# A change to a kernel

A Trainium2 kernel in raw Bass. Each change is traced through the code before it is run; then its result is given, and at the end why.

## The inputs

From the reference program:

~~~python
kernel_name = 'mk_vit_tower_d1_tok_img1024_r4_5ddfb6'
~~~

The reference program's inputs, by name, type and shape:

~~~text
x: float32 [128, 3, 224, 224]
L0_tok_W: float32 [256, 768]
L0_tok_b: float32 [256]
L0_attn_w_lqkv: float32 [128, 384]
L0_attn_b_lqkv: float32 [384]
L0_attn_w_gqkv: float32 [128, 384]
L0_attn_b_gqkv: float32 [384]
L0_attn_w_comp: float32 [1024, 256]
L0_attn_b_comp: float32 [256]
L0_attn_w_lproj: float32 [128, 128]
L0_attn_b_lproj: float32 [128]
L0_attn_w_gproj: float32 [128, 128]
L0_attn_b_gproj: float32 [128]
L0_attn_w_gate: float32 [256, 2]
L0_attn_b_gate: float32 [2]
L0_ffn_w_gate: float32 [1024, 256]
L0_ffn_w_up: float32 [1024, 256]
L0_ffn_w_down: float32 [256, 1024]
~~~

## The kernel

This version passes the check below. Parts that the changes do not touch are left out, as marked.

~~~python
from contextlib import ExitStack
import concourse.bass as bass
from concourse import mybir
F32 = mybir.dt.float32
BF16 = mybir.dt.bfloat16
I16 = mybir.dt.int16
ALU = mybir.AluOpType
ACT = mybir.ActivationFunctionType
AX_X = mybir.AxisListType.X
P = 128
IMAGES, CHANNELS, SIDE, PATCH = 128, 3, 224, 16
TOK = (SIDE // PATCH) ** 2
E = 256
LD = E // 2
KP = CHANNELS * PATCH * PATCH // P
HEADS, HD = 8, 16
R = 4
GI = 4
GT = GI * TOK
NG = IMAGES // GI
TP = 112
NT = GT // TP
# ... lines 23 to 28 left out
HALF = INNER // 2
NK = INNER // P
PARTS = 3
# ... lines 32 to 40 left out
OW = LD + 2
SLOTS = GI + 1
# ... lines 43 to 45 left out
PIECES = tuple(2 if s == GLOBAL else 3 for s in range(SLOTS))
D_BANKS = sum(PIECES)
BATCHES = ((0, 3), (3, NT))
EARLY = 3
EMBED_BANK = (4, 5, 6, 6, 5, 6, 6)
O_BANK = (0, 1, 0, 1, 0, 2, 3)
MOMENTS = 4
# ... lines 53 to 72 stand in the diff
def chunks(s):
    return 0 if s >= SLOTS else G_CHUNKS if s == GLOBAL else CHUNKS
def score_bank_uses():
    uses = [("c", 0, c) for c in range(CHUNKS)]
    for s in range(SLOTS):
# ... lines 78 to 80 left out
USE = {u: k for k, u in enumerate(score_bank_uses())}
S_BANKS = len(USE)
def build(nc, a, out):
    ctx = ExitStack()
    with ctx:
        def sb(name, shape, dt):
            return ctx.enter_context(nc.sbuf_tensor(name, shape, dt))
        def sem(name):
            return ctx.enter_context(nc.semaphore(name))
        w_tok = sb("w_tok", [P, KP, E], F32)
        b_tok = sb("b_tok", [TP, E], F32)
# ... lines 92 to 96 left out
        b_c = sb("b_c", [P, 1], F32)
        w_o = sb("w_o", [P, 2, OW], F32)
        w_gate = sb("w_gate", [P, 2, 2], F32)
# ... lines 100 to 105 stand in the diff
        w_mean = sb("w_mean", [P, 3], F32)
        w_scale = sb("w_scale", [P, 3], F32)
        w_inv = sb("w_inv", [P, 3], F32)
# ... lines 109 to 120 left out
        xt = sb("xt", [P, KP, GT], F32)
# ... lines 122 to 151 left out
        aot = sb("aot", [P, GT], F32)
        gaot = sb("gaot", [P, GT], F32)
        pr = sb("pr", [TP, NT, 2, OW], F32)
# ... lines 155 to 158 left out
        h2 = sb("h2", [TP, NT, E], F32)
# ... lines 160 to 170 left out
        sg = sb("sg", [TP, 2, HALF], F32)
        prod = sb("prod", [TP, 2, INNER], F32)
        pq = sb("pq", [TP, 4, 6], F32)
        p16 = sb("p16", [TP, 2, INNER], I16)
        ptt = sb("ptt", [P, 2, NK, TP], BF16)
        res = sb("res", [TP, 2, E], F32)
# ... lines 177 to 180 left out
        bank = [ctx.enter_context(nc.psum_tensor(f"bank{i}", [P, 512], F32)) for i in range(8)]
        S = {n: sem(n) for n in (*ONCE, *(n for names in EACH_GROUP.values() for n in names))}
# ... lines 183 to 207 left out
        def _(sp):
# ... lines 209 to 232 left out
            def feed_forward(g, more):
                for t in range(NT):
                    if more and t == 3:
                        spread_pair(g + 1, 0)
                    if more and t == 5:
                        spread_global(g + 1)
                    if more and t == 6:
                        spread_pair(g + 1, 1)
                    sp.wait_ge(S["res_ready"], at(g, NT, t + 1))
                    sp.dma_start(o_dram[g, t * TP:(t + 1) * TP, :], res[:, t % 2, :]
                                 ).then_inc(S[f"out{t % 2}"], 16)
# ... lines 244 to 253 left out
        def _(pe):
            for n in EACH_GROUP["tensor"]:
                pe.sem_inc(S[n], 1)
            mm = pe.matmul
            def setup():
                pe.wait_ge(S["consts"], PARTS)
                pe.wait_ge(S["ones_set"], 1)
                pe.wait_ge(S["w_in"], 16 * len(SETUP))
                for j in range(2):
                    m = mm(bank[0][:, 2 * j:2 * j + 2], w_ot[:, j, :], w_gate[:, j, :], start=True, stop=True)
                m.then_inc(S["wo_ps"], 1)
                pe.wait_ge(S["ocb"], 1)
                for j in range(2):
                    m = mm(bank[1][0:TP, 0:2], b_ocb[:, j, :], w_gate[:, j, :], start=(j == 0), stop=(j == 1))
                m.then_inc(S["bo_ps"], 1)
                for j in range(3):
                    pe.wait_ge(S["raw_sum"], j + 1)
                    mm(bank[1 + j][:, 0:1], ones[:, :], w_sum[:, j:j + 1], start=True, stop=True).then_inc(S["tot_ps"], 1)
            def embed(g, t):
                if t == 0:
                    pe.wait_ge(S["x_in"], at(g, 16, 16))
                else:
# ... lines 276 to 284 stand in the diff
                pe.wait_ge(S["ln1t_ready"], at(g, NT, t))
                for k in range(2):
                    m = pe.transpose(bank[7][:, k * TP:(k + 1) * TP], ln1[:, t % 2, k * P:(k + 1) * P],
                                     id_f[0:TP, 0:TP])
                m.then_inc(S["ln1t_ps"], 1)
            def project_qk(g, n):
                i, pair = n % 2, n // 2
                if n == 0:
                    pe.wait_ge(S["ln1t_ready"], at(g, NT, -(-PAIR // TP)))
                    pe.wait_ge(S["h_ready"], at(g, NT, NT))
                else:
                    pe.wait_ge(S["rest_ready"], at(g, 4, n))
                    if n == 2:
                        pe.wait_ge(S["gv_ready"], at(g, 1, 1))
                mm(bank[6][:, 0:PAIR], w_l[:, i * LD:(i + 1) * LD], ln1t[:, 0, pair * PAIR:(pair + 1) * PAIR],
                   start=True, stop=True).then_inc(S["qk_ps"], 1)
            def project_v(g, pair):
                if pair == 0:
                    pe.wait_ge(S["grest_ready"], at(g, 2, 2))
# ... lines 304 to 363 left out
            def turn_shifts(g, s):
                pe.wait_ge(S["mpart_ready"], at(g, SLOTS, s + 1))
# ... lines 366 to 373 left out
            def scores_t(g, s, j):
                if j == 0:
                    pe.wait_ge(S["s_read"], at(g, S_BANKS, USE["m", s] + 1))
                d = sum(PIECES[:s]) + j
                if d >= 2:
                    pe.wait_ge(S["exp_ready"], at(g, D_BANKS, d - 1))
# ... lines 380 to 386 stand in the diff
                if s == GLOBAL:
                    for p, b in enumerate(two):
                        mm(b[0:CP, 0:HEADS * CT], id_b[:, 0:CP], mask_gt[:, :, :].rearrange("p h c -> p (h c)"),
                           start=True, stop=False, skip_group_check=True)
                        c0 = (2 * j + p) * CT
                        for hd in range(HEADS):
                            o = b[0:CP, hd * CT:(hd + 1) * CT]
                            mm(o, gks[:, hd, c0:c0 + CP], gqs[:, hd, c0:c0 + CT], start=False, stop=False,
                               skip_group_check=True)
                            m = mm(o, pick[:, hd, 0:CP], mt[:, s % 2, j, CP * p:CP * p + CT],
                                   start=False, stop=True, skip_group_check=True)
                elif j < 2:
                    for i in range(4):
# ... lines 400 to 404 left out
                        mm(o, ks[:, hd, c0:c0 + K0], qs[:, hd, c0:c0 + TOK], start=False, stop=False,
                           skip_group_check=True)
                        m = mm(o, pick[:, hd, :], mt_row(s), start=False, stop=True, skip_group_check=True)
                else:
                    for hd in range(HEADS):
# ... lines 410 to 416 left out
                        m = mm(o, pick[:, hd, 0:K1], mt[:, s % 2, 1, 0:K1], start=False, stop=True,
                               skip_group_check=True)
# ... lines 419 to 461 left out
            def attention(g):
                for s in range(SLOTS):
# ... lines 464 to 479 left out
                    for j in range(3):
# ... lines 481 to 491 left out
                        if s == SLOTS - 1 and j < 2:
                            project_out(g, 0, 2 * j, 2 - j)
            def project_out(g, i, skip=0, count=NT):
                first, last = BATCHES[i]
                pe.wait_ge(S["aot_ready"], at(g, SLOTS, 3 if i == 0 else SLOTS))
# ... lines 497 to 505 stand in the diff
                turn_heads(g, SLOTS - 2)
                weigh(g, SLOTS - 1, 0)
                weigh(g, SLOTS - 1, 1)
                if more:
                    embed(g + 1, 0)
                turn_out(g, SLOTS - 1)
                if more:
                    embed(g + 1, 1)
                turn_heads(g, SLOTS - 1)
                turn_z(g, 0)
                project_out(g, 1)
                if more:
                    embed(g + 1, 2)
# ... lines 519 to 525 left out
            def up(g, t, half):
# ... lines 527 to 530 left out
                else:
                    pe.wait_ge(S["pr_ready"], at(g, NT, NT))
# ... lines 533 to 538 left out
            def turn_prod(g, t):
                pe.wait_ge(S["p16_ready"], at(g, NT, t + 1))
                if t:
                    pe.wait_ge(S["ptt_ready"], at(g, NT, t))
                b = bank[4][:, :].bitcast(BF16)
                for k in range(NK):
                    m = pe.transpose(b[:, k * TP:(k + 1) * TP], p16[:, t % 2, k * P:(k + 1) * P].bitcast(BF16),
                                     id_b[0:TP, 0:TP])
                m.then_inc(S["pt_ps"], 1)
# ... lines 548 to 554 stand in the diff
            def feed_forward(g, more):
                for t in range(NT):
                    carried = more and t + 2 < NT
                    up(g, t, 0)
                    if more and t == 0:
# ... lines 560 to 562 left out
                        embed(g + 1, EARLY)
# ... lines 564 to 566 left out
                    if t + 1 < NT and t != 2:
                        if more:
                            pe.wait_ge(S["ln1t_ready"], at(g + 1, NT, min(t + 2, NT)))
# ... lines 570 to 606 left out
                if more:
                    project_v(g + 1, 1)
                    for c in range(CHUNKS // 2, CHUNKS):
# ... lines 610 to 615 stand in the diff
                    turn_ln1(0, t - 1)
            turn_ln1(0, NT - 1)
            project_qk(0, 0)
# ... lines 619 to 625 left out
            pe.wait_ge(S["clipped"], 6)
            pe.wait_ge(S["bo_ready"], 1)
# ... lines 628 to 637 left out
        def _(act):
            for n in EACH_GROUP["scalar"]:
                act.sem_inc(S[n], 1)
            def ident(dst, src, bias=0.0, scale=1.0):
                return act.activation(dst, src, ACT.Identity, bias=bias, scale=scale)
            def setup():
                act.wait_ge(S["w_in"], 16 * len(SETUP))
                act.wait_ge(S["ones_set"], 1)
# ... lines 646 to 651 stand in the diff
                    act.wait_ge(S["v_ps"], at(g, 2, 0))
                act.copy(ln1t[:, :, t * TP:(t + 1) * TP],
                         bank[7][:, 0:2 * TP].rearrange("p (k c) -> p k c", k=2)).then_inc(S["ln1t_ready"], 1)
            def normalise1(g, t):
                act.wait_ge(S["nb1_ready"], at(g, NT, t + 1))
                act.wait_ge(S["ln1t_ps"], at(g, NT, t - 1) if t >= 1 else at(g, NT, 0))
                b = slice(t % MOMENTS, t % MOMENTS + 1)
                ident(ln1[:, t % 2, :], h[:, t, :], bias=nb1[:, b], scale=rs1[:, b]).then_inc(S["ln1_ready"], 1)
            def high_part(g, n):
# ... lines 661 to 663 left out
                ident(part[:, n, 0, :], bank[6][:, 0:PAIR], bias=b_l[:, n % 2:n % 2 + 1]).then_inc(S["hi_ready"], 1)
            def keep_values(g, pair):
                act.wait_ge(S["v_ps"], at(g, 2, pair + 1))
                if pair == 0:
                    act.wait_ge(S["av_ps"], at(g, SLOTS, 0))
                src = bank[7][:, :].rearrange("p (i j h d) -> p i j h d", i=2, j=2, h=HEADS)
                for i in range(2):
                    act.copy(va[:, 2 * pair + i, :, 0:HD], src[:, i, 0, :, :]).then_inc(S["v_ready"], 1)
# ... lines 672 to 675 left out
            def high_global(g):
# ... lines 677 to 682 left out
                act.copy(vg[:, :, :, 0:HD], bank[6][0:CP, :].rearrange("p (i h d) -> p i h d", i=GI, h=HEADS)
                         ).then_inc(S["gv_ready"], 1)
            def exps(g, s):
                if s >= 2:
                    act.wait_ge(S["av_ps"], at(g, SLOTS, s - 1))
                for j in range(PIECES[s]):
                    d = sum(PIECES[:s]) + j
                    act.wait_ge(S["st_ps"], at(g, D_BANKS, d + 1))
                    lo = 3 + 2 * (d % 2)
                    if s == GLOBAL:
                        for p in range(2):
                            c = (2 * j + p) * HEADS * CT
                            m = act.activation(pt0[0:CP, s % 2, :, :].rearrange("p h c -> p (h c)")[:, c:c + HEADS * CT],
                                               bank[lo + p][0:CP, 0:HEADS * CT], ACT.Exp, scale=HD ** -0.5)
                    elif j < 2:
                        for p in range(2):
                            hd = 4 * j + 2 * p
                            m = act.activation(pt0[:, s % 2, hd:hd + 2, :].rearrange("p h c -> p (h c)"),
                                               bank[lo + p][:, 0:PAIR], ACT.Exp, scale=HD ** -0.5)
                    else:
                        for p in range(2):
# ... lines 704 to 711 stand in the diff
                    act.wait_ge(S["tb_ps"], at(g, SLOTS, s - 1))
                act.copy(ots[:, s % 2, :, 0:TOK],
                         bank[7][:, 0:2 * TOK].rearrange("p (k c) -> p k c", k=2)).then_inc(S["ot_ready"], 1)
            def keep_heads(g, s):
                act.wait_ge(S["at_ps"], at(g, SLOTS, s + 1))
                if s == 0:
                    act.wait_ge(S["o_ps"], at(g, NT, 0))
                if s != GLOBAL:
                    m = ident(aot[:, image(s) * TOK:(image(s) + 1) * TOK], bank[2][:, 0:TOK], bias=b_l[:, 2:3])
# ... lines 721 to 724 left out
            def gate_exp(g, i):
                b = slice(*BATCHES[i])
                act.wait_ge(S["lcen_ready"], at(g, 2, i + 1))
                act.activation(lg[:, b, :], lg[:, b, :], ACT.Exp).then_inc(S["lexp_ready"], 1)
            def attention(g):
                for s in range(SLOTS + 1):
                    if s >= 2:
                        keep_heads(g, s - 2)
                    if s >= 1:
# ... lines 734 to 744 stand in the diff
                    act.wait_ge(S["up_ps"], at(g, 2 * NT, 2 * t - 2))
                act.copy(zt[:, t % 2, :, :],
                         bank[7][:, :].bitcast(I16)[:, 512:512 + 2 * TP].rearrange("p (k c) -> p k c", k=2)
                         ).then_inc(S["zt_ready"], 1)
            def silu(g, t, half):
                n = 2 * t + half
                act.wait_ge(S["up_ps"], at(g, 2 * NT, n + 1))
                if half == 0 and t in (BATCHES[0][0], BATCHES[1][0]):
                    act.wait_ge(S["au_ready"], at(g, 2, 1 if t == 0 else 2))
                act.wait_ge(S["prod_ready"], at(g, 2 * NT, n - 1) if n >= 1 else at(g, 2 * NT, 0))
                act.activation(sg[:, half, :], bank[2 * half][0:TP, :], ACT.Silu,
                               scale=au[:, 0, t:t + 1]).then_inc(S["sg_ready"], 1)
            def quantise(g, t):
                act.wait_ge(S["pf_ready"], at(g, NT, t + 1))
                if t >= 2:
                    act.wait_ge(S["pt_ps"], at(g, NT, t - 1))
                act.activation(p16[:, t % 2, :], prod[:, t % 2, :], ACT.Copy,
                               scale=pq[:, t % 4, 3:4]).then_inc(S["p16_ready"], 1)
            def quantise_ln2(g, t):
# ... lines 764 to 767 left out
                act.activation(z16[:, t % 2, :], y2[:, t, :], ACT.Copy, scale=zq[:, 3, t:t + 1]
                               ).then_inc(S["z_ready"], 1)
            def normalise2(g, t):
                if t in (BATCHES[0][0], BATCHES[1][0]):
                    act.wait_ge(S["nb2_ready"], at(g, 2, 1 if t == 0 else 2))
                if t == 0:
# ... lines 774 to 784 stand in the diff
                        silu(g, t, 1)
                        keep_ln1t(g + 1, 0)
                        keep_ln1t(g + 1, 1)
# ... lines 788 to 790 left out
                    elif t + 1 < NT:
                        keep_z(g, t + 1)
                    if t != 2 and not (more and t == 0):
                        silu(g, t, 1)
                    if t == 1:
                        for n in range(*BATCHES[1]):
                            normalise2(g, n)
                    if more and t + 2 < NT:
                        normalise1(g + 1, t + 2)
                    if t + 2 < NT and t not in (1, 2):
                        quantise_ln2(g, t + 2)
                    if more and t == 3:
                        high_part(g + 1, 0)
                    if more and t == 5:
                        high_global(g + 1)
# ... lines 806 to 816 stand in the diff
                        high_part(g + 1, 1)
                    if more and t == 4:
# ... lines 819 to 831 stand in the diff
            high_global(0)
            high_part(0, 2)
            high_part(0, 3)
            keep_values(0, 0)
# ... lines 836 to 843 stand in the diff
            for n in EACH_GROUP["vector"]:
                dve.sem_inc(S[n], 1)
            def tt(o, x0, x1, op):
                return dve.tensor_tensor(o, x0, x1, op)
            def ts(o, x0, s1, s2, op0, op1=None):
                return dve.tensor_scalar(o, x0, s1, s2, op0, op1) if op1 is not None else \
                    dve.tensor_scalar(o, x0, s1, s2, op0)
            def setup():
                dve.memset(ones[:, :], 1.0).then_inc(S["ones_set"], 1)
                dve.wait_ge(S["w_in"], 16 * len(SETUP))
                dve.wait_ge(S["wo_ps"], 1)
                dve.tensor_copy(w_o[:, :, LD:OW], bank[0][:, 0:4].rearrange("p (j c) -> p j c", j=2)
                                ).then_inc(S["wo_ready"], 1)
# ... lines 857 to 862 stand in the diff
                    dve.wait_ge(S["ffw_in"], 16 * (j + 1))
                    dve.tensor_reduce(w_sum[:, j:j + 1], w_raw, AX_X, ALU.add,
                                      apply_absolute_value=True).then_inc(S["raw_sum"], 1)
                    dve.wait_ge(S["tot_ps"], j + 1)
                    ts(w_mean[:, j:j + 1], bank[1 + j][:, 0:1], 1.0 / (E * INNER), 1e-5, ALU.mult, ALU.max
                       ).then_inc(S["scaled"], 1)
                    dve.wait_ge(S["scaled"], 3 * j + 1)
                    dve.reciprocal(w_scale[:, j:j + 1], w_mean[:, j:j + 1]).then_inc(S["scaled"], 1)
                    dve.wait_ge(S["scaled"], 3 * j + 2)
                    dve.reciprocal(w_inv[:, j:j + 1], w_scale[:, j:j + 1]).then_inc(S["scaled"], 1)
                    ts(w_raw, w_raw, w_scale[:, j:j + 1], 1.0, ALU.mult, ALU.min).then_inc(S["clipped"], 1)
                    dve.wait_ge(S["clipped"], 2 * j + 1)
                    ts(w_cl, w_raw, -1.0, None, ALU.max).then_inc(S["raw_free"], 1)
# ... lines 876 to 884 stand in the diff
            def moments1(g, t):
                dve.wait_ge(S["stats1a"], at(g, NT, t + 1))
                if t >= MOMENTS:
                    dve.wait_ge(S["ln1_ready"], at(g, NT, t - MOMENTS + 1))
                dve.memset(spare[:, t % MOMENTS:t % MOMENTS + 1], 0.0)
                dve.bn_aggr(mv1[:, t % MOMENTS, :], stat1[:, t % MOMENTS, :]).then_inc(S["stats1"], 1)
            def rest_part(g, n):
                dve.wait_ge(S["hi_ready"], at(g, 4, n + 1))
                if n >= 2:
                    dve.wait_ge(S["low_ready"], at(g, 4, n - 1))
                dve.scalar_tensor_tensor(rest[:, n % 2, :], bank[6][:, 0:PAIR], b_l[:, n % 2:n % 2 + 1],
                                         part[:, n, 0, :], ALU.add, ALU.subtract).then_inc(S["rest_ready"], 1)
            def rest_global(g):
                dve.wait_ge(S["ghi_ready"], at(g, 1, 1))
                for i in range(2):
                    dve.scalar_tensor_tensor(grest[:, i, :], bank[7][:, i * 256:i * 256 + GC], b_g[:, i:i + 1],
                                             gpart[:, i, 0, :], ALU.add, ALU.subtract).then_inc(S["grest_ready"], 1)
                for i in range(2):
                    dve.wait_ge(S["grest_ready"], at(g, 2, i + 1))
                    dve.tensor_copy(gpart[:, i, 1, :], grest[:, i, :]).then_inc(S["gmid_ready"], 1)
            def negated_max(g, s, c):
# ... lines 906 to 910 left out
                src = bank[k % 2]
# ... lines 912 to 918 left out
                dve.tensor_reduce(o, i, AX_X, ALU.max, negate=True).then_inc(S["s_read"], 1)
            def keep_shifts(g, s):
# ... lines 921 to 925 left out
                dve.tensor_copy(mt[0:PARTS * HEADS, s % 2, :, :].rearrange("p j c -> p (j c)")[:, 0:n],
                                bank[k % 2][0:PARTS * HEADS, 0:P].bitcast(BF16)[:, 0:n]).then_inc(S["s_read"], 1)
            def divide(g, s):
                dve.wait_ge(S["tb_ps"], at(g, SLOTS, s + 1))
                if s >= 2:
                    dve.wait_ge(S["at_ps"], at(g, SLOTS, s - 1))
                src = bank[2][:, :].rearrange("p (j h c) -> p j h c", j=2, h=HEADS)
                dve.reciprocal(rden[:, :, :], src[:, :, :, HD]).then_inc(S["rden_ready"], 1)
                dve.wait_ge(S["rden_ready"], at(g, SLOTS, s + 1))
                for j in range(2):
                    m = tt(ao[:, s % 2, j, :].rearrange("p (h d) -> p h d", h=HEADS), src[:, j, :, 0:HD],
                           rden[:, j, :].unsqueeze(2).to_broadcast([P, HEADS, HD]), ALU.mult)
                m.then_inc(S["ao_ready"], 1)
# ... lines 939 to 948 stand in the diff
                tt(lmax[:, b], lg[:, b, 0], lg[:, b, 1], ALU.max).then_inc(S["lmax_ready"], 1)
                dve.wait_ge(S["lmax_ready"], at(g, 2, i + 1))
                tt(lg[:, b, :], lg[:, b, :], lmax[:, b].unsqueeze(2).to_broadcast([TP, last - first, 2]), ALU.subtract
                   ).then_inc(S["lcen_ready"], 1)
            def gated_sum(g, i):
                first, last = BATCHES[i]
                b = slice(first, last)
                dve.wait_ge(S["lexp_ready"], at(g, 2, i + 1))
                tt(lsum[:, b], lg[:, b, 0], lg[:, b, 1], ALU.add).then_inc(S["lsum_ready"], 1)
                dve.wait_ge(S["lsum_ready"], at(g, 2, i + 1))
                dve.reciprocal(lmax[:, b], lsum[:, b]).then_inc(S["lrec_ready"], 1)
                dve.wait_ge(S["lrec_ready"], at(g, 2, i + 1))
# ... lines 961 to 966 stand in the diff
                                                     h[:, t, j * LD:(j + 1) * LD], ALU.mult, ALU.add)
                    m.then_inc(S["h2_ready"], 1)
                for t in range(first, last):
                    dve.wait_ge(S["h2_ready"], at(g, NT, t + 1))
                    dve.bn_stats(stat2[:, t, :], h2[:, t, :]).then_inc(S["stats2a"], 1)
                dve.wait_ge(S["stats2a"], at(g, NT, last))
                dve.memset(spare[:, MOMENTS:], 0.0)
                for t in range(first, last):
                    m = dve.bn_aggr(mv2[:, t, :], stat2[:, t, :])
                m.then_inc(S["stats2"], 1)
            def scales2(g, i):
                first, last = BATCHES[i]
# ... lines 979 to 983 left out
                dve.wait_ge(S["ymax_ready"], at(g, NT, last))
# ... lines 985 to 987 left out
                ts(au[:, 0, b], zq[:, 1, b], w_inv[0:TP, 0:1], 1.0 / QMAX, ALU.mult, ALU.mult)
                ts(au[:, 1, b], zq[:, 1, b], w_inv[0:TP, 1:2], 1.0 / QMAX, ALU.mult, ALU.mult).then_inc(S["au_ready"], 1)
                dve.wait_ge(S["yscale_ready"], at(g, 2, i + 1))
                dve.tensor_scalar(zq[:, 3, b], zq[:, 2, b], QMAX, None, ALU.mult).then_inc(S["yinv_ready"], 1)
            def product(g, t, half):
                n = 2 * t + half
                dve.wait_ge(S["sg_ready"], at(g, 2 * NT, n + 1))
                if t >= 2 and half == 0:
# ... lines 996 to 1035 stand in the diff
                    for c in range(min(ahead, 2)):
                        negated_max(g, s + 1, c)
                    keep_shifts(g, s)
                    for c in range(2, ahead - 1):
                        negated_max(g, s + 1, c)
                    if s == SLOTS - 1:
# ... lines 1042 to 1045 left out
                        negated_max(g, s + 1, ahead - 1)
            def finish_attention(g, more):
                gated_sum(g, 0)
                divide(g, SLOTS - 1)
# ... lines 1050 to 1061 stand in the diff
                for t in range(NT):
                    product(g, t, 0)
# ... lines 1064 to 1074 stand in the diff
                        rest_global(g + 1)
                    if more and t == 6:
# ... lines 1077 to 1087 stand in the diff
                keep_prod_t(g, NT - 1)
# ... lines 1089 to 1099 stand in the diff
            rest_part(0, 0)
            rest_part(0, 1)
            rest_global(0)
# ... lines 1103 to 1106 left out
            with dve.Fori(0, NG - 1) as g:
# ... lines 1108 to 1114 left out
        def _(pool):
# ... lines 1116 to 1153 left out
            def layernorm_factors(var, mean, ve, nm, rs, nb, names, g, per, t):
                n = var.shape[1]
                add, neg, rstd, done = names
# ... lines 1157 to 1163 left out
            def factors1(g, t):
                b = slice(t % MOMENTS, t % MOMENTS + 1)
                pool.wait_ge(S["stats1"], at(g, NT, t + 1))
                if t >= MOMENTS:
                    pool.wait_ge(S["ln1_ready"], at(g, NT, t - MOMENTS + 1))
                layernorm_factors(mv1[:, b, 1], mv1[:, b, 0], ve1[:, b], nm1[:, b], rs1[:, b], nb1[:, b],
                                  ("ve1_ready", "nm1_ready", "rstd1", "nb1_ready"), g, NT, t)
            def factors2(g, i):
                b = slice(*BATCHES[i])
                pool.wait_ge(S["stats2"], at(g, 2, i + 1))
                pool.wait_ge(S["y2_ready"], at(g, NT, 0))
                layernorm_factors(mv2[:, b, 1], mv2[:, b, 0], ve2[:, b], nm2[:, b], rs2[:, b], nb2[:, b],
                                  ("ve2_ready", "nm2_ready", "rstd2", "nb2_ready"), g, 2, i)
            def low_part(g, n):
                pool.wait_ge(S["rest_ready"], at(g, 4, n + 1))
                pool.tensor_tensor(part[:, n, 1, :], rest[:, n % 2, :], zero[:, 0, 0:1].to_broadcast([P, PAIR]), ALU.add
                                   ).then_inc(S["mid_ready"], 1)
                pool.wait_ge(S["mid_ready"], at(g, 4, n + 1))
                pool.tensor_tensor(part[:, n, 2, :], rest[:, n % 2, :], part[:, n, 1, :], ALU.subtract
                                   ).then_inc(S["low_ready"], 1)
            def split_shifts(g, s):
                b = s % 2
                c = chunks(s)
                pool.wait_ge(S["s_read"], at(g, S_BANKS, USE["c", s, c - 1] + 1))
                if s >= 2:
                    pool.wait_ge(S["s_ps"], at(g, S_BANKS, USE["m", s - 2] + 1))
                hi, mid, low = (mpart[:, b, :, i, :] for i in range(PARTS))
                pool.tensor_tensor(hi, nmax[:, b, :, :], zero[:, :, :], ALU.add).then_inc(S["mhi_ready"], 1)
                pool.wait_ge(S["mhi_ready"], at(g, SLOTS, s + 1))
                pool.tensor_tensor(nrest[:, b, :, :], nmax[:, b, :, :], hi, ALU.subtract).then_inc(S["mrest_ready"], 1)
                pool.wait_ge(S["mrest_ready"], at(g, SLOTS, s + 1))
                pool.tensor_tensor(mid, nrest[:, b, :, :], zero[:, :, :], ALU.add).then_inc(S["mmid_ready"], 1)
                pool.wait_ge(S["mmid_ready"], at(g, SLOTS, s + 1))
                pool.tensor_tensor(low, nrest[:, b, :, :], mid, ALU.subtract).then_inc(S["mpart_ready"], 1)
            def low_global(g):
                for i in range(2):
# ... lines 1200 to 1229 stand in the diff
        return np.asarray(inputs[name])
    def rows(m):
        return np.ascontiguousarray(m.reshape(-1, P, m.shape[1]).transpose(1, 0, 2))
# ... lines 1233 to 1237 left out
    x = arr("x").reshape(NG, GI, CHANNELS, n, PATCH, n, PATCH)
# ... lines 1239 to 1276 left out
~~~

## The check

Each version is built for the chip and then run in the instruction-level simulator with its race detector on. The run must end, and the outputs must be finite and agree with the reference within bounds. A version can fail by a data race, a semaphore race, a deadlock, NaN or inf, wrong values, a read of memory that it has not written, or a refusal by the build. The simulator fills memory that was never written with NaN and refuses most reads of bytes that still belong to an earlier tile. The race detector takes semaphore waits and drains, with what follows from them, as order. Queue order serves between TensorE's matmuls and transposes, except in the row-tile case below; on another engine it does not order a compute instruction's write after an earlier compute instruction's read, whatever the distance. It also counts as data races, when nothing orders them, two engines on one PSUM bank and 32-partition quadrant, reads included; two matmuls from different row tiles of one tiling mode into one bank and quadrant; and two Pool instructions in which different Q7 cores both read or both write the same 16 partitions, the cores being counted from each operand's start partition. A wait on an engine's compute instruction covers its earlier compute instructions. Most reads of SBUF or PSUM bytes last written under another tensor's name are refused, padding included.

## Change 1, to the kernel above

~~~diff
--- before.py
+++ after.py
@@ -53,20 +53,20 @@
 MM_ROWS = P
 def at(g, per, n):
     return g * per + n + 1
-ONCE = """w_in ffw_in raw_free raw_sum tot_ps scaled clipped wo_ps wo_ready bo_ps bo_a bo_ready ocb ones_set
+ONCE = """w_in ffw_in raw_free raw_sum tot_ps scaled clipped wo_ps wo_ready bo_ps bo_a bo_ready bias_hi bias_rest bias_mid bias_ready ocb ones_set
     filled consts""".split()
 EACH_GROUP = {
     "sync": "x_in stk0 stk1 stkg out0 out1".split(),
     "tensor": """tok_ps ln1t_ps qk_ps v_ps comp_ps gqk_ps gv_ps s_ps st_ps av_ps tb_ps at_ps o_ps z_ps up_ps
         pt_ps dn_ps""".split(),
-    "scalar": """ln1_ready ln1t_ready hi_ready v_ready cg_ready ghi_ready gv_ready exp_ready ot_ready
+    "scalar": """h_ready pr_ready dn_read ln1_ready ln1t_ready hi_ready v_ready cg_ready ghi_ready gv_ready exp_ready ot_ready
         aot_ready lexp_ready y2_ready z_ready zt_ready sg_ready p16_ready""".split(),
-    "vector": """h_ready stats1a stats1 rest_ready grest_ready gmid_ready s_read rden_ready
-        ao_ready pr_ready lg_ready lmax_ready lcen_ready lsum_ready lrec_ready gw_ready h2_ready stats2a
+    "vector": """stats1a stats1 rest_ready grest_ready gmid_ready s_read rden_ready
+        ao_ready lg_ready lmax_ready lcen_ready lsum_ready lrec_ready gw_ready h2_ready stats2a
         stats2 ymax_ready yclip_ready yscale_ready au_ready yinv_ready prod_ready pmax_ready
-        pclip_ready pscale_ready pinv_ready pf_ready ptt_ready res_ready""".split(),
+        pclip_ready pscale_ready pinv_ready pf_ready ptt_ready""".split(),
     "gpsimd": """ve1_ready nm1_ready rstd1 nb1_ready mid_ready low_ready glow_ready mhi_ready mrest_ready mmid_ready
-        mpart_ready ve2_ready nm2_ready rstd2 nb2_ready""".split(),
+        mpart_ready res_ready ve2_ready nm2_ready rstd2 nb2_ready""".split(),
 }
 def image(s):
     return s if s < GLOBAL else s - 1
@@ -100,6 +100,9 @@
         b_gate = sb("b_gate", [TP, 2], F32)
         b_oc = sb("b_oc", [P, 2], F32)
         b_o = sb("b_o", [TP, 2, OW], F32)
+        bt_parts = sb("bt_parts", [PARTS * 32, E], BF16)
+        bo_parts = sb("bo_parts", [PARTS * 32, 2 * OW], BF16)
+        add_bias = sb("add_bias", [PARTS * 32, TP], BF16)
         w_up = sb("w_up", [P, 2, 2 * INNER], BF16)
         w_dn = sb("w_dn", [P, NK, E], BF16)
         w_sum = sb("w_sum", [P, 3], F32)
@@ -276,9 +279,10 @@
                     before = [n for n in range(t) if EMBED_BANK[n] == EMBED_BANK[t]]
                     if before:
                         pe.wait_ge(S["h_ready"], at(g, NT, before[-1] + 1))
+                o = bank[EMBED_BANK[t]][0:TP, 0:E]
+                mm(o, add_bias[:, :], bt_parts[:, :], start=True, stop=False)
                 for k in range(KP):
-                    m = mm(bank[EMBED_BANK[t]][0:TP, 0:E], xt[:, k, t * TP:(t + 1) * TP], w_tok[:, k, :],
-                           start=(k == 0), stop=(k == KP - 1))
+                    m = mm(o, xt[:, k, t * TP:(t + 1) * TP], w_tok[:, k, :], start=False, stop=(k == KP - 1))
                 m.then_inc(S["tok_ps"], 1)
             def turn_ln1(g, t):
                 pe.wait_ge(S["ln1_ready"], at(g, NT, t + 1))
@@ -380,7 +384,7 @@
                 elif d == 0:
                     pe.wait_ge(S["ptt_ready"], at(g, NT, 0))
                 else:
-                    pe.wait_ge(S["res_ready"], at(g, NT, 0))
+                    pe.wait_ge(S["dn_read"], at(g, NT, 0))
                     pe.wait_ge(S["rest_ready"], at(g, 4, 4))
                 two = bank[3 + 2 * (d % 2):5 + 2 * (d % 2)]
                 c0 = image(s) * TOK
@@ -497,9 +501,12 @@
                 for t in range(first + skip, min(first + skip + count, last)):
                     if 2 <= t < 5:
                         pe.wait_ge(S["pr_ready"], at(g, NT, t - 1))
+                    mm(bank[O_BANK[t]][0:TP, :].rearrange("p (j c) -> p j c", j=2)[:, :, 0:OW], add_bias[:, :],
+                       bo_parts[:, :].rearrange("p (j c) -> p j c", j=2), start=True, stop=False,
+                       skip_group_check=True)
                     for j, src in enumerate((aot, gaot)):
                         m = mm(bank[O_BANK[t]][0:TP, j * 256:j * 256 + OW], src[:, t * TP:(t + 1) * TP],
-                               w_o[:, j, :], start=True, stop=True)
+                               w_o[:, j, :], start=False, stop=True, skip_group_check=True)
                     m.then_inc(S["o_ps"], 1)
             def finish_attention(g, more):
                 may_weigh(g, SLOTS - 1)
@@ -548,7 +555,7 @@
             def down(g, t):
                 pe.wait_ge(S["ptt_ready"], at(g, NT, t + 1))
                 if t:
-                    pe.wait_ge(S["res_ready"], at(g, NT, t))
+                    pe.wait_ge(S["dn_read"], at(g, NT, t))
                 for k in range(NK):
                     m = mm(bank[5][0:TP, 0:E], ptt[:, t % 2, k, :], w_dn[:, k, :], start=(k == 0), stop=(k == NK - 1))
                 m.then_inc(S["dn_ps"], 1)
@@ -610,6 +617,7 @@
                         score_chunk(g + 1, 0, c)
                 down(g, NT - 1)
             setup()
+            pe.wait_ge(S["bias_ready"], 2 * PARTS)
             for t in range(NT):
                 embed(0, t)
                 if t:
@@ -646,6 +654,23 @@
                 for j in range(2):
                     m = act.activation(b_ocb[:, j, :], ones[:, 0:TP], ACT.Copy, scale=b_oc[:, j:j + 1])
                 m.then_inc(S["ocb"], 1)
+            def keep_h(g, t, again=True):
+                act.wait_ge(S["tok_ps"], at(g, NT, t + 1))
+                if again:
+                    act.wait_ge(S["h2_ready"], at(g, NT, t + 1 - NT))
+                act.copy(h[:, t, :], bank[EMBED_BANK[t]][0:TP, 0:E]).then_inc(S["h_ready"], 1)
+            def keep_projections(g, t):
+                act.wait_ge(S["o_ps"], at(g, NT, t + 1))
+                act.copy(pr[:, t, :, :], bank[O_BANK[t]][0:TP, :].rearrange("p (j c) -> p j c", j=2)[:, :, 0:OW]
+                         ).then_inc(S["pr_ready"], 1)
+            def scale_down(g, t):
+                b = t % 2
+                act.wait_ge(S["dn_ps"], at(g, NT, t + 1))
+                act.wait_ge(S["pinv_ready"], at(g, NT, t + 1))
+                n = 4 if b == 0 else 3
+                act.wait_ge(S[f"out{b}"], at(g, 16 * n, 16 * (t // 2)))
+                act.activation(res[:, b, :], bank[5][0:TP, 0:E], ACT.Copy, scale=pq[:, t % 4, 5:6]
+                               ).then_inc(S["dn_read"], 1)
             def keep_ln1t(g, t):
                 act.wait_ge(S["ln1t_ps"], at(g, NT, t + 1))
                 if t == 0:
@@ -704,8 +729,11 @@
                             m = act.activation(pt1[:, s % 2, 4 * p:4 * p + 4, :].rearrange("p h c -> p (h c)"),
                                                bank[lo + p][0:K1, 0:4 * K1], ACT.Exp, scale=HD ** -0.5)
                     m.then_inc(S["exp_ready"], 1)
-                    if s == SLOTS - 1 and j == 1:
-                        gate_exp(g, 0)
+                    if s == SLOTS - 1:
+                        for t in ((0, 1), (2,), ())[j]:
+                            keep_projections(g, t)
+                        if j == 2:
+                            gate_exp(g, 0)
             def keep_out(g, s):
                 act.wait_ge(S["av_ps"], at(g, SLOTS, s + 1))
                 if s >= 2:
@@ -734,11 +762,24 @@
                         keep_out(g, s - 1)
                     if s < SLOTS:
                         exps(g, s)
+            def finish_attention(g, more):
                 for t in range(*BATCHES[0]):
                     normalise2(g, t)
+                if more:
+                    keep_h(g + 1, 0)
                 keep_heads(g, SLOTS - 1)
                 quantise_ln2(g, 0)
                 quantise_ln2(g, 1)
+                if more:
+                    keep_h(g + 1, 1)
+                keep_z(g, 0)
+                for t in range(*BATCHES[1]):
+                    keep_projections(g, t)
+                if more:
+                    normalise1(g + 1, 0)
+                    keep_h(g + 1, 2)
+                    normalise1(g + 1, 1)
+                gate_exp(g, 1)
             def keep_z(g, t):
                 act.wait_ge(S["z_ps"], at(g, NT, t + 1))
                 if t >= 2:
@@ -774,11 +815,6 @@
                     act.wait_ge(S["z_ready"], at(g, NT, 0))
                 ident(y2[:, t, :], h2[:, t, :], bias=nb2[:, t:t + 1], scale=rs2[:, t:t + 1]).then_inc(S["y2_ready"], 1)
             def feed_forward(g, more):
-                keep_z(g, 0)
-                if more:
-                    normalise1(g + 1, 0)
-                    normalise1(g + 1, 1)
-                gate_exp(g, 1)
                 for t in range(NT):
                     silu(g, t, 0)
                     if more and t == 0:
@@ -806,11 +842,15 @@
                     if more and t == 6:
                         high_part(g + 1, 3)
                         keep_values(g + 1, 0)
+                    if t >= 2:
+                        scale_down(g, t - 2)
                     if t:
                         quantise(g, t - 1)
                     if t == 2:
                         keep_z(g, t + 1)
                         quantise_ln2(g, t + 2)
+                    if more and t + EARLY < NT:
+                        keep_h(g + 1, t + EARLY)
                     if more and t + 2 < NT:
                         keep_ln1t(g + 1, t + 2)
                     if more and t == 3:
@@ -819,13 +859,19 @@
                         keep_compressed(g + 1)
                     if more and t == 5:
                         high_part(g + 1, 2)
+                scale_down(g, NT - 2)
                 quantise(g, NT - 1)
                 if more:
                     keep_values(g + 1, 1)
+                scale_down(g, NT - 1)
             setup()
             for t in range(NT):
-                normalise1(0, t)
-                keep_ln1t(0, t)
+                keep_h(0, t, again=False)
+                if t:
+                    normalise1(0, t - 1)
+                    keep_ln1t(0, t - 1)
+            normalise1(0, NT - 1)
+            keep_ln1t(0, NT - 1)
             high_part(0, 0)
             high_part(0, 1)
             keep_compressed(0)
@@ -836,8 +882,10 @@
             keep_values(0, 1)
             with act.Fori(0, NG - 1) as g:
                 attention(g)
+                finish_attention(g, True)
                 feed_forward(g, True)
             attention(NG - 1)
+            finish_attention(NG - 1, False)
             feed_forward(NG - 1, False)
         @block.vector
         def _(dve):
@@ -857,6 +905,28 @@
                 dve.wait_ge(S["bo_ps"], 1)
                 tt(b_o[:, 0, LD:OW], bank[1][0:TP, 0:2], b_gate[:, :], ALU.add).then_inc(S["bo_a"], 1)
                 dve.memset(b_o[:, 1, LD:OW], 0.0).then_inc(S["bo_ready"], 1)
+                dve.memset(add_bias[:, :], 0.0).then_inc(S["bias_hi"], 1)
+                dve.wait_ge(S["bias_hi"], 1)
+                for n in range(PARTS):
+                    m = dve.memset(add_bias[32 * n:32 * n + 1, :], 1.0)
+                dve.wait_ge(S["bo_ready"], 1)
+                dve.wait_ge(S["bo_a"], 1)
+                left = aot[0:PARTS * 32, 0:2 * OW]
+                mid = sg[0:PARTS * 32, 0, :].bitcast(BF16)[:, 0:2 * OW]
+                for i, (src, parts, width) in enumerate(((b_tok[0:PARTS * 32, :], bt_parts, E),
+                                                         (b_o[0:PARTS * 32, :, :].rearrange("p j c -> p (j c)"),
+                                                          bo_parts, 2 * OW))):
+                    lo, md = left[:, 0:width], mid[:, 0:width]
+                    dve.tensor_copy(parts[:, :], src).then_inc(S["bias_hi"], 1)
+                    dve.wait_ge(S["bias_hi"], i + 2)
+                    if i:
+                        dve.wait_ge(S["bias_ready"], PARTS)
+                    tt(lo, src, parts[:, :], ALU.subtract).then_inc(S["bias_rest"], 1)
+                    dve.wait_ge(S["bias_rest"], i + 1)
+                    dve.tensor_copy(md, lo).then_inc(S["bias_mid"], 1)
+                    dve.wait_ge(S["bias_mid"], i + 1)
+                    dve.tensor_copy(parts[32:64, :], md[32:64, :]).then_inc(S["bias_ready"], 1)
+                    tt(parts[64:96, :], lo[64:96, :], md[64:96, :], ALU.subtract).then_inc(S["bias_ready"], 2)
             def ternary_weights():
                 dst = (w_up[:, :, 0:INNER], w_up[:, :, INNER:], w_dn[:, :, :].rearrange("p c e -> p (c e)"))
                 for j in range(3):
@@ -876,9 +946,6 @@
                     dve.wait_ge(S["raw_free"], j + 1)
                     cl = w_cl if j == 2 else w_cl.rearrange("p (k c) -> p k c", k=2)
                     dve.tensor_copy(dst[j], cl).then_inc(S["clipped"], 1)
-            def keep_h(g, t):
-                dve.wait_ge(S["tok_ps"], at(g, NT, t + 1))
-                tt(h[:, t, :], bank[EMBED_BANK[t]][0:TP, 0:E], b_tok[:, :], ALU.add).then_inc(S["h_ready"], 1)
             def stats1(g, t):
                 dve.wait_ge(S["h_ready"], at(g, NT, t + 1))
                 dve.bn_stats(stat1[:, t % MOMENTS, :], h[:, t, :]).then_inc(S["stats1a"], 1)
@@ -939,10 +1006,6 @@
             def gate_logits(g, i):
                 first, last = BATCHES[i]
                 b = slice(first, last)
-                for t in range(first, last):
-                    dve.wait_ge(S["o_ps"], at(g, NT, t + 1))
-                    tt(pr[:, t, :, :], bank[O_BANK[t]][0:TP, :].rearrange("p (j c) -> p j c", j=2)[:, :, 0:OW],
-                       b_o[:, :, :], ALU.add).then_inc(S["pr_ready"], 1)
                 dve.wait_ge(S["pr_ready"], at(g, NT, last))
                 tt(lg[:, b, :], pr[:, b, 0, LD:OW], pr[:, b, 1, LD:OW], ALU.add).then_inc(S["lg_ready"], 1)
                 dve.wait_ge(S["lg_ready"], at(g, 2, i + 1))
@@ -961,6 +1024,8 @@
                 tt(gw[:, b, :], lg[:, b, :], lmax[:, b].unsqueeze(2).to_broadcast([TP, last - first, 2]), ALU.mult
                    ).then_inc(S["gw_ready"], 1)
                 dve.wait_ge(S["gw_ready"], at(g, 2, i + 1))
+                if i == 0:
+                    dve.wait_ge(S["res_ready"], at(g, NT, 0))
                 for t in range(first, last):
                     for j in range(2):
                         m = dve.scalar_tensor_tensor(h2[:, t, j * LD:(j + 1) * LD], pr[:, t, j, 0:LD], gw[:, t, j:j + 1],
@@ -996,40 +1061,26 @@
                     dve.wait_ge(S["p16_ready"], at(g, NT, t - 1))
                 tt(prod[:, t % 2, half * HALF:(half + 1) * HALF], bank[2 * half + 1][0:TP, :], sg[:, half, :], ALU.mult
                    ).then_inc(S["prod_ready"], 1)
-            def scale_product(g, t, carried):
+            def scale_product(g, t):
                 b = t % 4
                 dve.wait_ge(S["prod_ready"], at(g, 2 * NT, 2 * t + 2))
                 dve.tensor_reduce(pq[:, b, 0:1], prod[:, t % 2, :], AX_X, ALU.max, apply_absolute_value=True
                                   ).then_inc(S["pmax_ready"], 1)
-                if carried is not None:
-                    keep_h(carried, t + EARLY)
                 dve.wait_ge(S["pmax_ready"], at(g, NT, t + 1))
                 dve.tensor_scalar(pq[:, b, 1:2], pq[:, b, 0:1], au[:, 1, t:t + 1], 1e-5, ALU.mult, ALU.max
                                   ).then_inc(S["pclip_ready"], 1)
-                if carried is not None:
-                    stats1(carried, t + EARLY)
                 dve.wait_ge(S["pclip_ready"], at(g, NT, t + 1))
                 dve.reciprocal(pq[:, b, 2:3], pq[:, b, 1:2]).then_inc(S["pscale_ready"], 1)
                 ts(pq[:, b, 5:6], w_inv[0:TP, 2:3], pq[:, b, 1:2], 1.0 / QMAX, ALU.mult, ALU.mult
                    ).then_inc(S["pinv_ready"], 1)
                 dve.wait_ge(S["pscale_ready"], at(g, NT, t + 1))
                 ts(pq[:, b, 3:4], pq[:, b, 2:3], QMAX, au[:, 1, t:t + 1], ALU.mult, ALU.mult).then_inc(S["pf_ready"], 1)
-                if carried is not None:
-                    moments1(carried, t + EARLY)
             def keep_prod_t(g, t):
                 dve.wait_ge(S["pt_ps"], at(g, NT, t + 1))
                 if t >= 2:
                     dve.wait_ge(S["dn_ps"], at(g, NT, t - 1))
                 dve.tensor_copy(ptt[:, t % 2, :, :].rearrange("p k c -> p (k c)"),
                                 bank[4][:, :].bitcast(I16)[:, 0:NK * TP]).then_inc(S["ptt_ready"], 1)
-            def result(g, t):
-                b = t % 2
-                dve.wait_ge(S["dn_ps"], at(g, NT, t + 1))
-                dve.wait_ge(S["pinv_ready"], at(g, NT, t + 1))
-                n = 4 if b == 0 else 3
-                dve.wait_ge(S[f"out{b}"], at(g, 16 * n, 16 * (t // 2)))
-                dve.scalar_tensor_tensor(res[:, b, :], bank[5][0:TP, 0:E], pq[:, t % 4, 5:6], h2[:, t, :],
-                                         ALU.mult, ALU.add).then_inc(S["res_ready"], 1)
             def attention(g):
                 for s in range(SLOTS):
                     ahead = chunks(s + 1)
@@ -1050,12 +1101,10 @@
                 scales2(g, 0)
                 if more:
                     for t in range(2):
-                        keep_h(g + 1, t)
                         stats1(g + 1, t)
                         moments1(g + 1, t)
                 gate_logits(g, 1)
                 if more:
-                    keep_h(g + 1, 2)
                     stats1(g + 1, 2)
                     moments1(g + 1, 2)
             def feed_forward(g, more):
@@ -1064,11 +1113,9 @@
                     product(g, t, 1)
                     if t == 0:
                         gated_sum(g, 1)
-                    scale_product(g, t, g + 1 if more and t + EARLY < NT else None)
+                    scale_product(g, t)
                     if t == 1:
                         scales2(g, 1)
-                    if t >= 2:
-                        result(g, t - 2)
                     if more and t == 3:
                         rest_part(g + 1, 0)
                     if more and t == 5:
@@ -1077,11 +1124,13 @@
                         rest_part(g + 1, 3)
                     if t:
                         keep_prod_t(g, t - 1)
+                    if more and t + EARLY < NT:
+                        stats1(g + 1, t + EARLY)
+                        moments1(g + 1, t + EARLY)
                     if more and t == 3:
                         rest_part(g + 1, 1)
                     if more and t == 5:
                         rest_part(g + 1, 2)
-                result(g, NT - 2)
                 if more:
                     for c in range(CHUNKS // 2):
                         negated_max(g + 1, 0, c)
@@ -1089,11 +1138,9 @@
                 if more:
                     for c in range(CHUNKS // 2, CHUNKS):
                         negated_max(g + 1, 0, c)
-                result(g, NT - 1)
             setup()
             ternary_weights()
             for t in range(NT):
-                keep_h(0, t)
                 stats1(0, t)
                 moments1(0, t)
             dve.wait_ge(S["clipped"], 6)
@@ -1200,30 +1247,47 @@
                     pool.wait_ge(S["gmid_ready"], at(g, 2, i + 1))
                     pool.tensor_tensor(gpart[:, i, 2, :], grest[:, i, :], gpart[:, i, 1, :], ALU.subtract
                                        ).then_inc(S["glow_ready"], 1)
-            def low_parts(g):
-                low_part(g, 0)
-                low_part(g, 1)
-                low_global(g)
-                low_part(g, 2)
-                low_part(g, 3)
+            def add_residual(g, t):
+                pool.wait_ge(S["dn_read"], at(g, NT, t + 1))
+                pool.tensor_tensor(res[:, t % 2, :], res[:, t % 2, :], h2[:, t, :], ALU.add
+                                   ).then_inc(S["res_ready"], 1)
+            def feed_forward(g, more):
+                factors2(g, 1)
+                for t in range(NT):
+                    if more and t + EARLY < NT:
+                        factors1(g + 1, t + EARLY)
+                    if more and t == 3:
+                        low_part(g + 1, 0)
+                    if t >= 2:
+                        add_residual(g, t - 2)
+                    if more and t == 3:
+                        low_part(g + 1, 1)
+                    if more and t == 5:
+                        low_global(g + 1)
+                        low_part(g + 1, 2)
+                    if more and t == 6:
+                        low_part(g + 1, 3)
+                add_residual(g, NT - 2)
+                add_residual(g, NT - 1)
             setup()
             for t in range(NT):
                 factors1(0, t)
-            low_parts(0)
+            low_part(0, 0)
+            low_part(0, 1)
+            low_global(0)
+            low_part(0, 2)
+            low_part(0, 3)
             with pool.Fori(0, NG - 1) as g:
                 for s in range(SLOTS):
                     split_shifts(g, s)
                 factors2(g, 0)
                 for t in range(EARLY):
                     factors1(g + 1, t)
-                factors2(g, 1)
-                for t in range(EARLY, NT):
-                    factors1(g + 1, t)
-                low_parts(g + 1)
+                feed_forward(g, True)
             for s in range(SLOTS):
                 split_shifts(NG - 1, s)
             factors2(NG - 1, 0)
-            factors2(NG - 1, 1)
+            feed_forward(NG - 1, False)
 def launch_arrays(inputs):
     import numpy as np
     def arr(name):
~~~

### Trace

1. The hunks in order.
 - Semaphores: four `bias_*` added; `h_ready`, `pr_ready`, `dn_read` go to scalar, `res_ready` to gpsimd.
 - New SBUF: `bt_parts`, `bo_parts`, `add_bias`, 96 partitions, BF16.
 - PE `embed` and `project_out` begin with a bias matmul; `scores_t` and `down` wait on `dn_read`; PE waits `bias_ready` 6 once.
 - ACT gains `keep_h`, `keep_projections`, `scale_down`, `finish_attention`; `gate_exp(g, 0)` moves behind piece 2.
 - DVE splits the biases in `setup`, loses `keep_h`, the `pr` writes and `result`; `gated_sum` waits on `res_ready`.
 - Pool gains `add_residual` and interleaves factors and low parts.

2. Do the bias operands hold the right bytes? `add_bias` is zeroed, then rows 0, 32 and 64 become 1.0 after `bias_hi` 1. For i=0, `parts` gets the bf16 source on 96 rows, `lo` the remainder, `md` its bf16 value; rows 32:64 take mid, rows 64:96 take lo minus mid. The three 1.0 rows therefore sum high, middle and low. This needs equal rows: `b_o`'s gate columns come from a row-constant `b_ocb`. The loads of `b_tok` and `b_o` are left out, but as added row-wise to tokens before, they were row copies. Closed.

3. Are the split's own hazards ordered? Rewriting `parts[32:64]` follows `bias_mid` i+1, which follows the subtraction's read. For i=1, `lo` and `md` are reused after `bias_ready` 3, raised by 1 and then 2 on one engine. The total is 6 = `2 * PARTS`, PE's wait. The `add_bias` row memsets precede later covered DVE instructions. Scratch `aot` has 784 columns against 260 needed; a `sg` half viewed as bf16 is wide enough too. Their later ACT writes descend from PE after that wait. The raw weight views are left out; `aot` cannot hold 2048 fp32 and `sg` has only 112 partitions.

4. Does `start=True` erase a neighbour in PSUM? The Trainium skill's PSUM page says it clears bits of the bank in the written quadrants. In `project_out` one bias matmul covers both 130-column halves of one bank; both following matmuls use `start=False` and add. `embed` likewise has one start followed by six additions. A contraction of 96 starts at partition 0, as does 128, so no second row tile arises.

5. Does `keep_h` overwrite `h` too soon? For the next group its wait is `(g+1)*7 + t+1-7+1`, equal to `at(g, NT, t+1)` of `h2_ready`. The residual sum reads `h` before that increment; ACT's own `normalise1` read precedes it through attention. At t=0 of `feed_forward`, tile 3 waits for `gated_sum(g, 1)`, which follows `product(g, 0, 1)`; ACT issued `silu(g, 0, 1)` before. The first `normalise1` read is ordered by `h_ready`, `stats1a`, the Pool factors and `nb1_ready`. Closed.

6. Is `pr` safe on ACT? Banks are 0,1,0,1,0,2,3; tile 2 waits `pr_ready` for tile 0, tile 3 for tile 1, tile 4 for tile 2. ACT takes tiles 0 and 1 behind piece 0, tile 2 behind piece 1. Score piece 12 needs exponential 10, issued before the tile 0 copy, and the copy needs only `o_ps`. Overwriting `pr` next group follows `keep_h(g+1, 6)`'s wait for all seven `h2_ready` counts.

7. Can `finish_attention` lock? PE runs `embed(g+1, 0)`, turns slot 4, runs `embed(g+1, 1)`, turns heads, then `turn_z`, `project_out(1)`, `embed(g+1, 2)`. ACT takes h0, heads, quantisation, h1, z0, projections 3 to 6, `normalise1(0)`, h2, `normalise1(1)`, then `gate_exp(g, 1)`. DVE does scales, stats 0 and 1, `gate_logits(g, 1)`, stats 2. Each wait looks to an earlier item of the other queues; Pool's factors 0 and 1 precede `factors2(g, 1)`.

8. Can the result path lock or race? `scale_down(t)` waits for the output DMA of t-2. At ACT t=4 tile 2 needs residual 0, which Pool does at t=2 behind `factors1(g+1, 5)`; that needs `keep_h(5)` at ACT t=2, already issued. At t=5, tile 3 needs residual 1, behind Pool's `factors1(6)` and `low_part(0)`, both fed at t=3. Pool waits `dn_read` before its in-place sum. DVE's next `h2` write waits `res_ready` of the whole previous group. Does DVE overwrite `pq[:, t%4, 5:6]` early? `product(t+4, 0)` waits for `silu(t+4, 0)`, behind `scale_down(t)` on ACT. Across groups the same order holds.

9. Is bank 5 free for `down(g, 0)`? It holds `embed(g+1, 4)`, once read by DVE ahead of `keep_prod_t(0)`; now ACT reads it behind `quantise(g, 0)`, so `ptt_ready` no longer carries this. `turn_ln1(g+1, 4)` waits `ln1t_ready` for tile 3, issued behind `keep_h(g+1, 4)`, and would cover it. The order of that turn and `down(g, 0)` is left out. The same missing lines fix whether `down(t-2)` precedes `turn_prod(t-1)`, which ACT's order now requires. Printed lines show no fault.

10. DVE lost several instructions between stats. `stat1` slots return after four tiles; `stats1a` of the next tile covers the earlier aggregation, even in the opening loop. `sb` growth is under 2 KiB per partition. ACT copies and scaled copies from PSUM to SBUF are legal, and Pool touches only SBUF.

11. No printed line yields a certain fault. The riskiest new access is ACT's bank 5 read of tile 4 against `down(g, 0)`, closed if the turn of tile 4, with its `ln1t_ready` wait, stands first. The forecast is a pass, with a race or a lock in the omitted PE order as the remaining risk.

Verdict before the run: it passes the check (chance of passing: 72 in 100).

### Result

The version deadlocked.

~~~text
DeadlockException: Deadlock detected!
simulate(): machine quiescent with 11 timeline(s) still parked — deadlock:
  Core 0: ACT waits for PE, PE waits for ACT.
  The program has branches, so an instruction said to be still to come may never run.
  Core 0: ACT is stuck at I-2811 (Activation, kernel.py:650): qk_ps (Sem128) is 5 and must be >= 6. PE I-1330 (Matmult, kernel.py:303) would add 1, but PE is stuck at it; 3 more instructions would add to it.
  Core 0: PE is stuck at I-1330 (Matmult, kernel.py:303): h_ready (Sem143) is 14 and must be >= 15. ACT I-2640 (TensorCopy, kernel.py:661) adds 1 on each pass of its loop, and ACT is stuck in that loop at I-2811; 6 more instructions would add to it.
  Core 0: DVE is stuck at I-3739 (TensorScalarPtr, kernel.py:962): hi_ready (Sem148) is 5 and must be >= 6. ACT I-2811 (Activation, kernel.py:650) would add 1, but ACT is stuck at it; 3 more instructions would add to it.
  Core 0: SP is stuck at I-4667 (FusedRegOps, just before kernel.py:245): res_ready (Sem202) is 2 and must be >= 3. PL I-4499 (TensorTensor, kernel.py:1252) adds 1 on each pass of its loop, and PL is stuck in that loop at I-4503; 13 more instructions would add to it.
  Core 0: PL is stuck at I-4503 (EventSemaphore, just before kernel.py:1204): stats1 (Sem163) is 14 and must 
~~~

## Trying a fix

ACT waits in `high_part(g + 1, 0)` for `qk_ps` 6, which for g=0 is `at(1, 4, 1)`, raised by `project_qk(1, 0)`. PE is stuck in that call because `h_ready` is 14 and must be 15, `at(1, NT, NT)`. The missing count is ACT's own `keep_h(1, 6)`. In `feed_forward` at t=3 the change places `keep_h(g + 1, t + EARLY)` below `high_part(g + 1, 0)`, so each queue waits for the other. DVE's `hi_ready` and SP's `res_ready` follow; Pool's line is cut after `stats1` 14. Bank 6 also holds tile 6's embedding, so PE's wait must stay. The repair must read tile 6 before that `high_part`. Tiles 3 to 5 run at t=0 to 2 and can stay; no other printed place has this order.

~~~diff
--- before.py
+++ after.py
@@ -837,4 +837,5 @@
                         quantise_ln2(g, t + 2)
                     if more and t == 3:
+                        keep_h(g + 1, NT - 1)
                         high_part(g + 1, 0)
                     if more and t == 5:
@@ -850,5 +851,5 @@
                         keep_z(g, t + 1)
                         quantise_ln2(g, t + 2)
-                    if more and t + EARLY < NT:
+                    if more and t + EARLY < NT - 1:
                         keep_h(g + 1, t + EARLY)
                     if more and t + 2 < NT:
~~~

PE likely issued `embed(1, 6)` before the stuck `project_qk`, while ACT stood at `high_part`, so `tok_ps` is fed; `h2_ready` is complete from t=0. `h_ready` then reaches 15 and the circle opens, with counts unchanged. The remaining risk: bank 5's read of tile 4 against `down(g, 0)`, and the left-out PE order of `down` and `turn_prod` at later tiles. Neither is settled by printed lines, which keeps the forecast moderate. Chance of passing: 70 in 100.

The patched version passed the check.

The run confirms that reading tile 6 ahead of `high_part(g + 1, 0)` cures the lock; the patched version was not run on a chip. The two hunks form one move and add no wait. `high_part` already depended on that read, so no part of the change is given up. The guess that PE had issued `embed(1, 6)` rested on PE lines that are left out; the pass bears it out, since that read would otherwise have waited behind the stuck `project_qk`. Neither feared risk, bank 5 or the left-out order of `down` and `turn_prod`, failed the check.

## Why change 1 failed

The deciding rule comes from the code and the message: an increment cannot sit behind an instruction that needs it. The Trainium skill calls ScalarE's queue strict FIFO, so a chip would hang too. Before the change, DVE's `scale_product` issued `keep_h(carried, t + EARLY)` ahead of `rest_part(g + 1, 0)`, on another queue than `high_part`, so the wait was fed.

The trace in hindsight. Step 8 went wrong. It says `factors1(6)` and `low_part(0)` are "both fed at t=3", without following what feeds them. `factors1(6)` needs DVE's `stats1(6)`, which needs ACT's `keep_h(6)`. `low_part(0)` needs `rest_part(0)`, then `high_part(0)`, then PE's `project_qk(0)`.

Step 5 treated `keep_h` only as an overwrite of `h`, and step 7 stopped at `finish_attention`, so the wait of `project_qk` on `h_ready` was never followed into `feed_forward`. That wait is printed, and so is the order of `high_part` and `keep_h` in ACT's loop body. The wait inside `high_part` is left out, but it reads bank 6, which `project_qk` writes.

Step 11's "No printed line yields a certain fault" is therefore false as well. Steps 9 and 11 placed the remaining doubt in bank 5 and in omitted PE order. The patched version still reads tile 4 from bank 5 behind `quantise(g, 0)`, still puts `scale_down` ahead of `quantise`, and passed.

To carry over. When a semaphore's producer moves to another engine's queue, or to a later place in its own, take every wait that cannot be met without the moved increment, and check that no instruction ahead of the producer in its new place depends on that wait. A wait for an earlier count does no harm. Do this for each count, the last of a group included, such as the seventh `h_ready` here.
